# Layer-norm statistics split between VectorE and GpSimd, and a new order for the g products and for the first pair's row sums and quotient in the step plan

A Trainium2 kernel in raw Bass, reviewed for correctness before it was run.

## The reference

~~~python
import numpy as np
import jax
import jax.numpy as jnp
def _softmax(x, axis=-1):
    return jax.nn.softmax(x, axis=axis)
def _gelu(x):
    return jax.nn.gelu(x, approximate=True)
def _silu(x):
    return jax.nn.silu(x)
def _sigmoid(x):
    return jax.nn.sigmoid(x)
def _layernorm(x, axis=-1, eps=1e-05):
    m = jnp.mean(x, axis=axis, keepdims=True)
    v = jnp.var(x, axis=axis, keepdims=True)
    return (x - m) / jnp.sqrt(v + eps)
def _scatter_add(tgt, idx, src, axis=0):
    return tgt.at[idx].add(src)
def _segment_sum(src, seg, n):
    return jax.ops.segment_sum(src, seg, n)
kernel_name = 'mk_xattn_ffn_d1_seqx_r8_e2d1ea'
def setup_inputs(seed: int=0):
    np.random.seed(seed)
    _w = jnp.asarray
    def _rec_inputs():
        import jax
        import jax.numpy as jnp
        _rk = jax.random.key(seed)
        x = -0.000125 + 0.9999 * jax.random.normal(jax.random.fold_in(_rk, 1), (4, 256, 128), jnp.float32)
        _lenS = 256 - jax.random.randint(jax.random.fold_in(_rk, 7), (4,), 0, max(1, 256 // 4) + 1, jnp.int32)
        _lenS2 = 1601 - jax.random.randint(jax.random.fold_in(_rk, 8), (4,), 0, max(1, 1601 // 4) + 1, jnp.int32)
        _ctx_768P = jax.random.normal(jax.random.fold_in(_rk, 11), (4, 16, 96), jnp.float32)
        _ctx_768c = jax.random.dirichlet(jax.random.fold_in(_rk, 511), 0.3 * jnp.ones((16,), jnp.float32), (4, 1601))
        _ctx_768t = jnp.einsum('bsk,bkd->bsd', _ctx_768c, _ctx_768P)
        _ctx_768t = _ctx_768t * jax.lax.rsqrt(jnp.mean(jnp.square(_ctx_768t)) + 1e-12) * 0.953939
        ctx_768 = 0.00272024 + 0.999456 * (_ctx_768t + 0.3 * jax.random.normal(jax.random.fold_in(_rk, 611), (4, 1601, 96), jnp.float32))
        return (x, ctx_768)
    x, ctx_768 = _rec_inputs()
    def _L0_xattn_setup():
        import jax, jax.numpy as jnp
        import numpy as np
        QUERY_DIM = 128
        CONTEXT_DIM = 96
        HEADS = 8
        DIM_HEAD = 64
        INNER = HEADS * DIM_HEAD
        key = jax.random.key(seed)
        ks = jax.random.split(key, 7)
        B, S, L = (8, 512, 77)
        x = jax.random.normal(ks[0], (B, S, QUERY_DIM), dtype=jnp.float32)
        context = jax.random.normal(ks[1], (B, L, CONTEXT_DIM), dtype=jnp.float32)
        Wq = jax.random.normal(ks[2], (QUERY_DIM, INNER), dtype=jnp.float32) * QUERY_DIM ** (-0.5)
        Wk = jax.random.normal(ks[3], (CONTEXT_DIM, INNER), dtype=jnp.float32) * CONTEXT_DIM ** (-0.5)
        Wv = jax.random.normal(ks[4], (CONTEXT_DIM, INNER), dtype=jnp.float32) * CONTEXT_DIM ** (-0.5)
        Wo = jax.random.normal(ks[5], (INNER, QUERY_DIM), dtype=jnp.float32) * INNER ** (-0.5)
        bo = jax.random.normal(ks[6], (QUERY_DIM,), dtype=jnp.float32) * 0.01
        return {'x': x, 'context': context, 'Wq': Wq, 'Wk': Wk, 'Wv': Wv, 'Wo': Wo, 'bo': bo}
    _L0_xattn_all = _L0_xattn_setup()
    _L0_xattn_in = {k: v for k, v in _L0_xattn_all.items() if k in ('Wq', 'Wk', 'Wv', 'Wo', 'bo')}
    del _L0_xattn_all
    def _L0_ffn_setup():
        import jax, jax.numpy as jnp
        import numpy as np
        D = 128
        H = 256
        E = 8
        TOP_K = 2
        N_SHARED = 1
        B, S = (2, 128)
        key = jax.random.key(seed)
        ks = jax.random.split(key, 12)
        sc = 0.02
        return {'hidden': jax.random.normal(ks[0], (B, S, D), jnp.float32), 'router_w': jax.random.normal(ks[1], (D, E), jnp.float32) * sc, 'router_b': jnp.zeros((E,), jnp.float32), 'sw1': jax.random.normal(ks[2], (D, H), jnp.float32) * sc, 'sb1': jnp.zeros((H,), jnp.float32), 'sw2': jax.random.normal(ks[3], (H, D), jnp.float32) * sc, 'sb2': jnp.zeros((D,), jnp.float32), 'rw1': jax.random.normal(ks[4], (E, D, H), jnp.float32) * sc, 'rb1': jnp.zeros((E, H), jnp.float32), 'rw2': jax.random.normal(ks[5], (E, H, D), jnp.float32) * sc, 'rb2': jnp.zeros((E, D), jnp.float32)}
    _L0_ffn_all = _L0_ffn_setup()
    _L0_ffn_in = {k: v for k, v in _L0_ffn_all.items() if k in ('router_w', 'router_b', 'sw1', 'sb1', 'sw2', 'sb2', 'rw1', 'rb1', 'rw2', 'rb2')}
    del _L0_ffn_all
    return {'x': x, 'ctx_768': ctx_768, 'L0_xattn_Wq': _L0_xattn_in['Wq'], 'L0_xattn_Wk': _L0_xattn_in['Wk'], 'L0_xattn_Wv': _L0_xattn_in['Wv'], 'L0_xattn_Wo': _L0_xattn_in['Wo'], 'L0_xattn_bo': _L0_xattn_in['bo'], 'L0_ffn_router_w': _L0_ffn_in['router_w'], 'L0_ffn_router_b': _L0_ffn_in['router_b'], 'L0_ffn_sw1': _L0_ffn_in['sw1'], 'L0_ffn_sb1': _L0_ffn_in['sb1'], 'L0_ffn_sw2': _L0_ffn_in['sw2'], 'L0_ffn_sb2': _L0_ffn_in['sb2'], 'L0_ffn_rw1': _L0_ffn_in['rw1'], 'L0_ffn_rb1': _L0_ffn_in['rb1'], 'L0_ffn_rw2': _L0_ffn_in['rw2'], 'L0_ffn_rb2': _L0_ffn_in['rb2']}
def reference(x, ctx_768, L0_xattn_Wq, L0_xattn_Wk, L0_xattn_Wv, L0_xattn_Wo, L0_xattn_bo, L0_ffn_router_w, L0_ffn_router_b, L0_ffn_sw1, L0_ffn_sb1, L0_ffn_sw2, L0_ffn_sb2, L0_ffn_rw1, L0_ffn_rb1, L0_ffn_rw2, L0_ffn_rb2):
    import jax
    import jax.numpy as jnp
    def _L0_xattn_ref(x, context, Wq, Wk, Wv, Wo, bo):
        import jax, jax.numpy as jnp
        import numpy as np
        QUERY_DIM = 128
        CONTEXT_DIM = 96
        HEADS = 8
        DIM_HEAD = 64
        INNER = HEADS * DIM_HEAD
        B, S, _ = x.shape
        L = context.shape[1]
        scale = DIM_HEAD ** (-0.5)
        q = (x @ Wq).reshape(B, S, HEADS, DIM_HEAD).transpose(0, 2, 1, 3)
        k = (context @ Wk).reshape(B, L, HEADS, DIM_HEAD).transpose(0, 2, 1, 3)
        v = (context @ Wv).reshape(B, L, HEADS, DIM_HEAD).transpose(0, 2, 1, 3)
        attn = jnp.einsum('bhsd,bhld->bhsl', q, k) * scale
        attn = jax.nn.softmax(attn, axis=-1)
        out = jnp.einsum('bhsl,bhld->bhsd', attn, v)
        out = out.transpose(0, 2, 1, 3).reshape(B, S, INNER)
        return out @ Wo + bo
    def _L0_ffn_ref(hidden, router_w, router_b, sw1, sb1, sw2, sb2, rw1, rb1, rw2, rb2):
        import jax, jax.numpy as jnp
        import numpy as np
        D = 128
        H = 256
        E = 8
        TOP_K = 2
        N_SHARED = 1
        B, S = (2, 128)
        b, s, d = hidden.shape
        T = b * s
        flat = hidden.reshape(T, d)
        router_logits = flat @ router_w + router_b
        router_probs = jax.nn.softmax(router_logits, axis=-1)
        topk_probs, topk_idx = jax.lax.top_k(router_probs, TOP_K)
        weights = jnp.zeros_like(router_probs).at[jnp.arange(T)[:, None], topk_idx].add(topk_probs)
        sh = jax.nn.gelu(flat @ sw1 + sb1, approximate=False)
        shared_out = (sh @ sw2 + sb2) / N_SHARED
        h1 = jax.nn.gelu(jnp.einsum('td,edh->teh', flat, rw1) + rb1[None], approximate=False)
        expert_out = jnp.einsum('teh,ehd->ted', h1, rw2) + rb2[None]
        mixed = jnp.einsum('ted,te->td', expert_out, weights)
        return (shared_out + mixed).reshape(b, s, d)
    x = x + _L0_xattn_ref(_layernorm(x, axis=-1), ctx_768, L0_xattn_Wq, L0_xattn_Wk, L0_xattn_Wv, L0_xattn_Wo, L0_xattn_bo)
    x = x + _L0_ffn_ref(_layernorm(x, axis=-1), L0_ffn_router_w, L0_ffn_router_b, L0_ffn_sw1, L0_ffn_sb1, L0_ffn_sw2, L0_ffn_sb2, L0_ffn_rw1, L0_ffn_rb1, L0_ffn_rw2, L0_ffn_rb2)
    return x
_drawn_inputs = setup_inputs
def setup_inputs(seed=0):
    import zlib
    import numpy as np
    out = dict(_drawn_inputs(seed))
    spreads = {'L0_ffn_router_b': (0.0, 0.77),
     'L0_ffn_sb1': (0.0, 0.575),
     'L0_ffn_sb2': (0.0, 0.1),
     'L0_ffn_rb1': (0.0, 0.8),
     'L0_ffn_rb2': (0.0, 0.393)}
    factors = {'L0_xattn_bo': 5.94, 'L0_ffn_router_w': 3.061, 'L0_ffn_rw1': 7.461, 'L0_ffn_rw2': 6.647}
    for name, (base, spread) in spreads.items():
        noise = np.random.default_rng([zlib.crc32(name.encode()), seed]).standard_normal(out[name].shape)
        drawn = base * np.exp(spread * noise) if base else spread * noise
        out[name] = jnp.asarray(drawn.astype(out[name].dtype))
    for name, factor in factors.items():
        out[name] = (out[name] * factor).astype(out[name].dtype)
    return out
~~~

## The kernel before

This version passed the check below.

Parts that the change does not touch are left out, as marked.

~~~python
from contextlib import ExitStack
import concourse.bass as bass
from concourse import mybir
P = 128
WARM = 13
REST_0 = 8
REST_1 = 7
REST_2 = 6
TOP = 2
RING = 4
SCORE_BANKS = 3
LAG = 2
LEAD = 2.5
SLOTS = 7
ALU = mybir.AluOpType
ACT = mybir.ActivationFunctionType
F32 = mybir.dt.float32
F32R = mybir.dt.float32r
AX = mybir.AxisListType
LN_EPS = 1e-5
def key_units(chunks):
    return [list(range(c, min(c + 2, chunks))) for c in range(0, chunks, 2)]
PE_US = {"scores": 0.7, "v": 0.7, "values": 0.43, "max": 0.19, "g": 0.71, "shift": 0.44, "sums": 0.43, "y": 1.75,
         "yt": 0.22, "xt": 0.22, "xn": 0.5, "router": 1.35, "wrow": 0.44}
DVE_US = {"max": 0.51, "g": 1.45, "shift": 0.72, "y": 0.5, "yt": 1.8, "xt": 0.95,
          "xn": 1.5, "router": 0.5, "rank": 2.6, "wrow": 0.7, "stats": 1.3, "quotient": 1.2, "add": 1.2}
EXP_US, COPY_US, TILING_US, HOP_US, ADDED_US = 0.6, 0.6, 0.2, 0.08, 3.0
def plan(batches, pairs, chunks, heads_per_pair, tiles, blocks, halves, experts):
    units = key_units(chunks)
    n_units = len(units)
    order = [(b, p) for b in range(batches) for p in range(pairs)]
    tasks = [("g", 0, 0)]
    n_v0 = 0
    for n, (b, p) in enumerate(order):
        maxima = [("max", b, p, i, t, k) for i in range(heads_per_pair) for t in range(tiles)
                  for k in range(blocks)]
        put = {}
        if n == 1:
            put.update({3: ("stats", 1), 6: ("stats", 2), 9: ("stats", 3)})
        if n == 2:
            put.update({3: ("normal", 1), 5: ("normal", 2), 7: ("normal", 3), 9: ("xn", 0), 11: ("xn", 1)})
        if n and n + 1 < len(order):
            put[len(maxima) - 3] = ("g",) + order[n + 1]
        for m, task in enumerate(maxima):
            tasks.append(task)
            if n == 0 and m >= 3 and m % 2:
                tasks.append(("v0", n_v0))
                n_v0 += 1
            if m in put:
                tasks.append(put[m])
        if n == 0:
            tasks.insert(8, ("m", 1))
            rest = [("v0", c) for c in range(n_v0, chunks)]
            tasks += rest[:2] + [("shift", b, p)] + rest[2:-2] + [("g",) + order[1]] + rest[-2:]
            start = len(tasks)
    last_max = {t[1:3]: n + 1 for n, t in enumerate(tasks) if t[0] == "max"}
    shifts = order[1:]
    behind = {(1, 2): [("ring", ("y",))], (3, 2): [("ring", ("yt",))], (5, 2): [("norm",)],
              (2, 3): [("ring", ("xt",))], (3, 3): [("ring", ("router",)), ("exp",)],
              (4, 3): [("rank",), ("best",)], (3, 6): [("ring", ("wrow",))]}
    main, held = [], []
    for n, (b, p) in enumerate(order):
        for u, unit in enumerate(units):
            for j, c in enumerate(unit):
                if p == 0 and b:
                    main.append(("ring", ("v", b, c)))
                main.append(("scores", (b, p, u, j)))
                if n and u < 2 and j == 1:
                    main.append(("quotient", order[n - 1] + (u,)))
            if p == 0 and b + 1 < batches and 0 < u <= blocks:
                main.append(("ctx", (b + 1, u - 1)))
            held += [("values", (b, p, u, j)) for j in range(len(unit))]
            if (b, p) == order[-2]:
                main += [("w2", e) for e in range(experts) if e * n_units // experts == u]
            for ago in (2, 3, 6):
                if n < ago:
                    continue
                qb, qp = order[n - ago]
                half = (qb + 1) * halves // batches - 1
                for x in behind.get((u, ago), []):
                    name = x[1][0] if x[0] == "ring" else x[0]
                    if qp == pairs - 1 and name in ("y", "yt", "xt"):
                        main.append(("ring", (name, qb)))
                    elif qp == pairs - 1 and name == "norm":
                        main.append((name, qb))
                    elif qp == pairs - 1 and (qb + 1) % (batches // halves) == 0:
                        main.append(("ring", (name, half)) if x[0] == "ring" else (name, half))
        main += held + [("sums", (b, p))] * (n + 1 < len(order))
        held = []
    def event(task):
        return task if task[0] in ("v0", "stats", "normal", "m") else ("ring", task)
    out, done = [event(t) for t in tasks[:start]], start
    pe = dve = act = 0.0
    free, exp_end, max_end, shift_end = [0.0] * RING, {}, {}, {}
    n_exp = 0
    index = {w: n for n, w in enumerate(order)}
    split = {0}
    def ready(task):
        return max_end.get(task[1:3], 0.0) if task[0] == "shift" else 0.0
    def put(x):
        nonlocal pe, dve, act
        out.append(x)
        name, w = x[1][0] if x[0] == "ring" else x[0], x[1]
        if x[0] == "ring":
            pe = max(pe, free[-RING], ready(w)) + PE_US[name]
            if name == "v":
                act = max(act, pe + HOP_US) + COPY_US
                free.append(act + HOP_US)
                return
        if name == "sums" and x[0] != "ring":
            pe += PE_US[name]
            return
        if name in DVE_US:
            dve = max(dve, pe + HOP_US) + DVE_US[name] if x[0] == "ring" else dve + DVE_US[name]
        if x[0] == "ring":
            free.append(dve + HOP_US)
        if name == "max":
            max_end[w[1:3]] = dve + 0.3
        if name == "shift":
            shift_end[w[1:3]] = dve + HOP_US
    last, apart = None, 0
    v_at = [i for i, x in enumerate(main) if x[0] == "ring" and x[1][0] == "v"] + [len(main) + 9]
    for i, x in enumerate(main):
        kind, w = x
        if v_at[0] <= i:
            v_at.pop(0)
            apart = 0
        if kind == "scores" or kind == "values" and last != "values":
            need = last_max[w[:2]] if kind == "scores" else 0
            n = index[w[0], w[1]] + (w[2] + 1) / n_units + LEAD
            while done < len(tasks) or shifts:
                if shifts and last_max[shifts[0]] <= done:
                    task = ("shift",) + shifts[0]
                    must = kind == "scores" and w[:2] == shifts[0] or last_max[shifts[0]] + 8 <= done
                    if must or max(max_end[shifts[0]], free[-RING]) <= pe and not (v_at[0] - i < 8 and apart):
                        put(("ring", task))
                        apart += 1
                        shifts.pop(0)
                        continue
                if done == len(tasks):
                    break
                task = tasks[done]
                pair = task[1] * pairs + task[2] if len(task) > 2 else 0
                at = free[-RING] if event(task)[0] == "ring" else pe
                if done >= need and (at > pe or pair > n or task[0] == "max" and task[1] not in split):
                    break
                if done >= need and v_at[0] - i < 8 and apart and event(task)[0] == "ring":
                    break
                apart += event(task)[0] == "ring"
                put(event(task))
                done += 1
        if kind == "scores":
            pe = max(pe, shift_end.get((w[0], w[1]), 0.0), exp_end.get(n_exp - SCORE_BANKS, 0.0)) + PE_US["scores"]
            act = max(act, pe + HOP_US) + EXP_US
            exp_end[n_exp] = act + HOP_US
            n_exp += 1
            out.append(x)
        elif kind == "values":
            if last != "values":
                pe += TILING_US
                dve = max(dve, pe + ADDED_US) + DVE_US["add"]
            pe += PE_US["values"]
            out.append(x)
        else:
            put(x)
            if kind == "ctx" and w[1] == blocks - 1:
                split.add(w[0])
        last = kind
    return out
def expert_order(half, experts):
    return [experts] + list(range(experts)) if half == 0 else list(range(experts)) + [experts]
def plan_experts(experts, chunks, halves, last_pair):
    b = last_pair[0]
    last = halves - 1
    per = (experts + 1) * chunks
    parts = [(None,)] * last + [(0, 1)]
    amid = {0: [("sums", last_pair), ("quotient", last_pair + (0,)), ("quotient", last_pair + (1,))], 2: [("ring", ("y", b))], 4: [("ring", ("xt", b))],
            5: [("ring", ("router", last)), ("exp", last)], 6: [("rank", last), ("best", last)], 8: [("ring", ("wrow", last))]}
    behind = {2: [("ring", ("yt", b))], 3: [("norm", b)]}
    out, n, waiting, weighted = [], 0, [], []
    for h in range(halves):
        for turn, e in enumerate(expert_order(h, experts)):
            new = list(range(n, n + chunks))
            out += [("first", i) for i in new]
            if e < experts:
                out.append(("ring", ("spread", h, e)))
            out += [("weigh", i) for i in new if e < experts]
            if h == 0:
                out += amid.get(turn, [])
            out += [("split", i) for i in weighted]
            weighted = new
            waiting.append(new)
            if len(waiting) > LAG:
                out += [("second", (i, part)) for i in waiting.pop(0) for part in parts[i // per]]
            if h and turn == LAG - 1:
                out.append(("out", (h - 1, None)))
            if h and turn == LAG:
                out.append(("ring", ("back", h - 1, None)))
            if h == 0:
                out += behind.get(turn, [])
            n += chunks
    out += [("split", i) for i in weighted]
# ... lines 203 to 207 left out
def build(nc, x, ctxT, WqkT, Wv, Wo, bo, router_w, router_b, sw1, sb1, sw2, sb2, rw1, rb1, rw2, rb2, out):
    B, S, D = x.shape
    C, L = ctxT.shape[1:]
    INNER = Wv.shape[1]
    E, _, H = rw1.shape
    DH = 64
    HEADS = INNER // DH
    PAIRS = HEADS // 2
    T = S // P
    NT = B * T
    FULL = L // P
    REST = L - FULL * P
    CH = FULL + 1
    UNITS = key_units(CH)
    NU = len(UNITS)
    ROWC = C
    BLOCKS = 4
    BW = -(-L // BLOCKS)
    BW += BW % 2
    SCALE = float(DH) ** -0.5
    NE = E + 1
    HK = H // P
    HALF = 512
    NHALF = B * S // HALF
    TH = HALF // P
    WLO = 32
# ... lines 234 to 240 left out
    O_BANK = 7
# ... lines 242 to 257 left out
    with ExitStack() as ctx:
        def sb(name, shape, dt=F32):
            return ctx.enter_context(nc.sbuf_tensor(name, shape, dt))
        def sem(name):
            return ctx.enter_context(nc.semaphore(name))
# ... lines 263 to 330 left out
        HID = (B * PAIRS * NU - NU) % SLOTS
        hid = probs[:, HID:HID + 2].rearrange("p a b c -> p (a b) c")
        HIDW = (HID + 2) % SLOTS
# ... lines 334 to 336 left out
        SPLITS = hid_hi.shape[1]
# ... lines 338 to 341 left out
        ps = ctx.enter_context(nc.psum_tensor("ps", [P, 8, 512], F32))
# ... lines 343 to 350 left out
        HB = 3
# ... lines 352 to 410 left out
        NI = len(items)
        LAST_LO = NI - 2 * HK
# ... lines 413 to 416 left out
        LAST_UNIT = B * PAIRS * NU
        LAST_PAIR = (B - 1, PAIRS - 1)
        HID_UNITS = LAST_UNIT - NU + 2
        HID_SUMS = (B * PAIRS - 1) * (NU - 1) + HID_UNITS - (LAST_UNIT - NU) - 1
        assert HID + 2 <= SLOTS and HIDW + 4 <= SLOTS and (HID_UNITS - 1) % SLOTS == HID + 1
        def adds(pair, u):
            return "dve" if u == NU - 1 or pair >= B * PAIRS - 2 or pair == B * PAIRS - 3 and u >= 4 else "pool"
        def add_probabilities(ops, engine, then_own, w):
            b, p, u, _ = w
            n, pair = unit_no(b, p, u), b * PAIRS + p
# ... lines 427 to 432 left out
            if u == 1:
                if pair >= 2:
                    engine.wait_ge(sums_filled, pair - 1)
                ops.tensor_tensor(acc, probs[:, (n - 1) % SLOTS], pr, ALU.add).then_inc(summed, 1)
            elif u < NU - 1:
                ops.tensor_tensor(acc, acc, pr, ALU.add).then_inc(summed, 1)
            else:
                then_own(ops.tensor_tensor(acc[:, 0], acc[:, 0], acc[:, 1], ALU.add))
                ops.tensor_tensor(acc[0:REST, 0], acc[0:REST, 0], pr[0:REST, 0], ALU.add).then_inc(summed, 1)
        @block.sync
        def _(sp):
            xv = x_sb[:].rearrange("p (b j) d -> p b (j d)", j=T)
            xd = x.rearrange("b (p j) d -> p b (j d)", j=T)
            def load_ctx(b):
                if b:
                    sp.wait_ge(ctx_lo_ready, BLOCKS * b)
                for i in range(1 if b else BLOCKS):
                    cs = slice(0, L) if b else quarter(i)
                    sp.dma_start(ctx_raw[:, cs], ctxT[b][:, cs]).then_inc(s_ctx[b] if b else s_ctx0[i], 16)
            sp.dma_start(xv[:, 0:1], xd[:, 0:1]).then_inc(s_x0, 16)
# ... lines 453 to 486 left out
        @block.gpsimd
        def _(pool):
            g = nc.gpsimd
            done = [0]
            def own(ins):
                done[0] += 1
                ins.then_inc(pool_done, 1)
            def then_own(ins):
                own(ins)
                pool.wait_ge(pool_done, done[0])
            def inverse_roots(tiles, round_no):
                pool.wait_ge(var_ready, round_no)
                if round_no == 1:
                    g.tensor_tensor(rstd[:, tiles], veps[:, tiles], neg_half[:, tiles], ALU.pow).then_inc(rstd_ready, 1)
                    return
                then_own(g.tensor_tensor(rstd[:, tiles], veps[:, tiles], neg_half[:, tiles], ALU.pow))
                g.tensor_tensor(shift[:, tiles], mv[:, tiles, 0], rstd[:, tiles], ALU.mult).then_inc(rstd_ready, 1)
            own(g.memset(ones[:], 1.0))
            own(g.memset(neg_half[:], -0.5))
            then_own(g.memset(ident[:], 0.0))
            g.affine_select(out=ident[:], in_=ident[:], compare_op=ALU.not_equal, fill=1.0, base=0,
                            pattern=[[-1, P]], channel_multiplier=1).then_inc(consts_ready, 1)
            own(g.memset(b2_rows[:], 0.0))
            then_own(g.memset(neg_max[:], 0.0))
            inverse_roots(slice(0, T), 1)
            def low_part(b, i):
                pool.wait_ge(ctx_hi_ready, BLOCKS * b + i + 1)
                cs = quarter(i)
                g.tensor_tensor(ctxT_lo[:, b % 2, cs], ctx_raw[:, cs], ctxT_hi[0:C, b % 2, cs].bitcast(F32),
                                ALU.subtract).then_inc(ctx_lo_ready, 1)
            low_part(0, 0)
            pool.wait_ge(s_wv, 16)
            pool.wait_ge(wv_hi_ready, 1)
            g.tensor_tensor(wv_lo[:], wv_sb, wv_hi[:].bitcast(F32), ALU.subtract).then_inc(w_split, 1)
            for i in range(1, BLOCKS):
                low_part(0, i)
            g.memset(ctxT_hi[C:C + 1, :, :].bitcast(F32), 1.0).then_inc(consts_ready, 1)
            pool.wait_ge(consts_ready, 2)
            then_own(g.memset(selectf[:], 0.0))
            for base in (0, -WLO):
                then_own(g.affine_select(out=selectf[:], in_=selectf[:], compare_op=ALU.not_equal, fill=1.0,
                                         base=base, pattern=[[-1, E]], channel_multiplier=1))
            g.tensor_copy(select[:], selectf[:]).then_inc(consts_ready, 1)
# ... lines 530 to 532 left out
            own(g.tensor_copy(w1_hi[:], w1_sb))
            then_own(g.tensor_copy(rw_hi[:], rw_sb[:]))
            g.tensor_tensor(w1_lo[:], w1_sb, w1_hi[:].bitcast(F32), ALU.subtract).then_inc(w_split, 1)
            g.tensor_tensor(rw_lo[:], rw_sb[:], rw_hi[:].bitcast(F32), ALU.subtract).then_inc(w_split, 1)
            pool.wait_ge(setup_filled, 3)
            g.memset(wrow, 0.0).then_inc(wrow_zero, 1)
            pool.wait_ge(wrow_zero, 1)
            g.memset(wrow[:, :, E:E + 1], 1.0).then_inc(wrow_zero, 1)
            pool.wait_ge(w_split, 3)
            pool.wait_ge(wrow_zero, 2)
            for kind, w in steps:
                if kind == "ctx":
                    low_part(*w)
                if kind == "best" and w < NHALF - 1:
                    pool.wait_ge(ranked, w + 1)
                    then_own(g.tensor_tensor(weight[:], rprob[:, :, 0:E], low[:, :, 0:E], ALU.subtract))
                    then_own(g.tensor_copy(w_hi[:], weight[:]))
                    hi = w_hi[:].bitcast(F32)
                    wr = wrow[:, w * TH:(w + 1) * TH, :]
                    g.tensor_copy(wr[:, :, 0:E], hi)
                    g.tensor_tensor(wr[:, :, WLO:WLO + E], weight[:], hi, ALU.subtract).then_inc(w_ready, 1)
                if kind == "w2":
                    pool.wait_ge(w2_hi_ready, w + 1)
                    g.tensor_tensor(w2_lo(w), w2_sb[:, w], w2_hi[:, w].bitcast(F32), ALU.subtract
                                    ).then_inc(w2_split, 1)
                if kind == "stats":
                    inverse_roots(slice(w * T, w * T + T), w + 1)
                if kind == "ring" and w[0] == "yt":
                    inverse_roots(slice(w[1] * T, w[1] * T + T), B + w[1] + 1)
                if kind == "split":
                    if w >= LAST_LO:
# ... lines 564 to 567 left out
                    g.tensor_tensor(hid_lo[:, w % SPLITS, :], activations(w), hid_hi[:, w % SPLITS, :].bitcast(F32),
                                    ALU.subtract).then_inc(hid_lo_ready, 1)
                if kind == "scores" and w[3] == 0 and adds(w[0] * PAIRS + w[1], w[2]) == "pool":
                    add_probabilities(g, pool, then_own, w)
        @block.scalar
        def _(act):
            def high_part(b, i):
# ... lines 575 to 578 left out
                nc.scalar.copy(ctxT_hi[0:C, b % 2, cs], ctx_raw[:, cs]).then_inc(ctx_hi_ready, 1)
            def normal(src, tiles, round_no):
                act.wait_ge(rstd_ready, round_no)
                for t in tiles:
                    ins = nc.scalar.activation(xn[:, t, :], src[:, t, :], ACT.Identity, bias=shift[:, t:t + 1],
# ... lines 584 to 595 left out
            for kind, w in steps:
# ... lines 597 to 604 left out
                elif kind == "norm":
                    if w == 0:
                        act.wait_ge(*taken(("xn", 1)))
                    normal(x1, range(w * T, (w + 1) * T), B + w + 1)
                elif kind == "ring" and w[0] == "v":
# ... lines 610 to 623 left out
                elif kind == "scores":
# ... lines 625 to 628 left out
                    if n >= SLOTS and j == 0:
                        act.wait_ge(values_done, n - SLOTS + 1)
                        pair, uu = (n - SLOTS) // NU, (n - SLOTS) % NU
                        act.wait_ge(summed, pair * (NU - 1) + max(uu, 1))
                    rows = P if UNITS[u][j] < FULL else REST
                    nc.scalar.activation(probs[0:rows, n % SLOTS, j, :], s_bank(chunk_no(*w))[0:rows, :], ACT.Exp,
# ... lines 635 to 671 left out
        def _(dve):
            v = nc.vector
            count = [0]
            def then_own(ins):
                count[0] += 1
                ins.then_inc(dve_done, 1)
                dve.wait_ge(dve_done, count[0])
            def halves(hi, lo, src, signal):
                then_own(v.tensor_copy(hi, src))
                v.tensor_tensor(lo, src, hi.bitcast(F32), ALU.subtract).then_inc(signal, 1)
            def moments(src, tiles):
                for t in tiles:
                    ins = v.bn_stats(stats[:, t, :], src[:, t, :])
                then_own(ins)
                for t in tiles:
                    ins = v.bn_aggr(mv[:, t, :], stats[:, t, :])
                then_own(ins)
                ts = slice(tiles[0], tiles[-1] + 1)
                v.tensor_scalar(mv[:, ts, 0], mv[:, ts, 0], -1.0, None, ALU.mult)
                v.tensor_scalar(veps[:, ts], mv[:, ts, 1], LN_EPS, None, ALU.add).then_inc(var_ready, 1)
            def quotient(b, p, i):
                pair, q = b * PAIRS + p, slice(i * P, i * P + P)
                dve.wait_ge(sums_filled, pair + 1)
                v.reciprocal(rden[:, q], sums_bank[:, q]).then_inc(rden_ready, 1)
                dve.wait_ge(rden_ready, 2 * pair + i + 1)
                v.tensor_tensor(oT[:, b % 2, p, q], o_bank[:, q], rden[:, q], ALU.mult).then_inc(sums_taken, 1)
            dve.wait_ge(s_x0, 16)
            moments(x_sb, range(T))
            dve.wait_ge(rstd_ready, 1)
            for t in range(T):
                ins = v.tensor_scalar(xn[:, t, :], x_sb[:, t, :], mv[:, t, 0:1], rstd[:, t:t + 1],
                                      ALU.add, ALU.mult)
            ins.then_inc(xn0_ready, 1)
            dve.wait_ge(first_ready, 1)
            hi, lo, src = m_parts(0)
            v.tensor_tensor(lo, src, hi.bitcast(F32), ALU.subtract).then_inc(setup_taken, 1)
            dve.wait_ge(first_ready, 2)
            v.tensor_tensor(xnT_lo[:, 0:S], ps[:, 7, 0:S], xnT_hi[:, 0:S].bitcast(F32), ALU.subtract
                            ).then_inc(setup_taken, 1)
            for kind, w in steps:
                if kind == "m":
                    dve.wait_ge(first_ready, 3)
                    hi, lo, src = m_parts(1)
                    v.tensor_tensor(lo, src, hi.bitcast(F32), ALU.subtract).then_inc(setup_taken, 1)
                if kind == "scores" and w[3] == 1 and adds(w[0] * PAIRS + w[1], w[2]) == "dve":
                    add_probabilities(v, dve, then_own, w)
                if kind == "values" and w[2:] == (0, 0):
                    add_probabilities(v, dve, then_own, (w[0], w[1], NU - 1, 0))
                if kind == "quotient":
                    quotient(*w)
                if kind == "ring" and w[0] != "v":
                    k = ring_no[w]
                    src = ring(k)
                    dve.wait_ge(ring_filled, k + 1)
                    b = w[1]
                    if w[0] == "xn":
                        t0 = T + 4 * b
                        t1 = min(t0 + 4, NT)
# ... lines 730 to 733 left out
                    elif w[0] == "g":
                        hs = slice(2 * w[2], 2 * w[2] + 2)
                        gv = src[0:C, :].rearrange("p (h s) -> p h s", h=2)
                        hi = g_hi[0:C, b % 2, hs, :]
                        v.tensor_copy(hi, gv).then_inc(g_hi_ready, 1)
                        dve.wait_ge(g_hi_ready, b * PAIRS + w[2] + 1)
                        v.tensor_tensor(g_lo[:, b % 2, hs, :], gv, hi.bitcast(F32), ALU.subtract
                                        ).then_inc(ring_taken, 1)
                    elif w[0] == "max":
                        _, b, p, i, t, blk = w
                        v.tensor_reduce(maxes[:, p % 2, i * T + t, blk:blk + 1], src[:, 0:BW], AX.X,
                                        ALU.max).then_inc(ring_taken, 1)
                        if (i, t, blk) == (1, T - 1, BLOCKS - 1):
                            dve.wait_ge(*taken(w))
                            v.tensor_reduce(neg_max[:, p % 2, :, C], maxes[:, p % 2, :, :], AX.X, ALU.max,
                                            negate=True).then_inc(max_ready, 1)
                    elif w[0] == "shift":
                        p = w[2]
                        v.tensor_copy(g_hi[C:C + 1, b % 2, 2 * p:2 * p + 2, :],
                                      src[C:C + 1, :].rearrange("p (h s) -> p h s", h=2)).then_inc(ring_taken, 1)
                    elif w[0] == "y":
                        v.tensor_scalar(yT[:], src[:, 0:S], biasT[:, NE * HK:NE * HK + 1], None,
                                        ALU.add).then_inc(ring_taken, 1)
                    elif w[0] == "yt":
                        tiles = range(b * T, (b + 1) * T)
                        v.tensor_tensor(x1[:, b * T:(b + 1) * T, :], src[:, 0:T * D].rearrange("p (t d) -> p t d", t=T),
                                        x_sb[:, b * T:(b + 1) * T, :], ALU.add).then_inc(ring_taken, 1)
                        dve.wait_ge(*taken(w))
                        moments(x1, tiles)
                    elif w[0] == "xt":
                        halves(xnT_hi[:, b * S:(b + 1) * S], xnT_lo[:, b * S:(b + 1) * S], src[:, 0:S], ring_taken)
                    elif w[0] == "router":
                        if b == 0:
                            dve.wait_ge(s_rw, 32)
                        v.tensor_tensor(logit[:], src[:, 0:TH * E].rearrange("p (t e) -> p t e", e=E),
                                        rb_sb[:].unsqueeze(1).to_broadcast([P, TH, E]), ALU.add).then_inc(ring_taken, 1)
                        dve.wait_ge(*taken(w))
                        ins = v.tensor_reduce(neg_lmax[:], logit[:], AX.X, ALU.max, negate=True)
                        if b < NHALF - 1:
                            ins.then_inc(logit_ready, 1)
                            continue
                        then_own(ins)
                        v.tensor_tensor(logit[:], logit[:], neg_lmax[:].unsqueeze(2).to_broadcast([P, TH, E]), ALU.add
                                        ).then_inc(logit_ready, 1)
                    elif w[0] == "back":
                        t = tokens(*w[1:])
                        t0, t1 = t.start // P, t.stop // P
                        v.tensor_tensor(out_sb[:, t0:t1, :], src[:, 0:(t1 - t0) * P].rearrange("p (t d) -> p t d", d=D),
                                        x1[:, t0:t1, :], ALU.add).then_inc(out_ready, 1)
                    elif w[0] == "wrow":
                        v.tensor_copy(wT[:, b * HALF:(b + 1) * HALF], src).then_inc(ring_taken, 1)
                elif kind == "rank":
                    dve.wait_ge(lexp_ready, w + 1)
                    then_own(v.tensor_reduce(lsum[:], lexp[:], AX.X, ALU.add))
                    then_own(v.reciprocal(rsum[:], lsum[:]))
                    if w == 0:
                        dve.wait_ge(consts_ready, 4)
                    else:
                        dve.wait_ge(w_ready, w)
                    then_own(v.tensor_tensor(rprob[:, :, 0:E], lexp[:], rsum[:].unsqueeze(2).to_broadcast([P, TH, E]),
                                             ALU.mult))
                    for t in range(TH):
                        ins = v.max(top8[:, t, :], rprob[:, t, 0:E])
                    then_own(ins)
                    then_own(v.memset(top8[:, :, TOP:8], -1.0))
                    for t in range(TH):
                        ins = v.match_replace(low[:, t, 0:E + 8 - TOP], top8[:, t, :], rprob[:, t, 0:E + 8 - TOP], 0.0)
                    ins.then_inc(ranked, 1)
                elif kind == "best" and w == NHALF - 1:
                    dve.wait_ge(ranked, w + 1)
                    dve.wait_ge(wrow_zero, 2)
                    then_own(v.tensor_tensor(weight[:], rprob[:, :, 0:E], low[:, :, 0:E], ALU.subtract))
                    then_own(v.tensor_copy(w_hi[:], weight[:]))
                    hi = w_hi[:].bitcast(F32)
                    wr = wrow[:, w * TH:(w + 1) * TH, :]
                    v.tensor_copy(wr[:, :, 0:E], hi)
                    v.tensor_tensor(wr[:, :, WLO:WLO + E], weight[:], hi, ALU.subtract).then_inc(w_ready, 1)
                elif kind == "stats":
                    dve.wait_ge(s_x, 16)
                    moments(x_sb, range(w * T, w * T + T))
                elif kind == "weigh":
                    n, (h, e, k) = w, items[w]
                    dve.wait_ge(hid_ready, n + 1)
                    dve.wait_ge(ring_filled, ring_no[("spread", h, e)] + 1)
                    if weighed[n] == 1:
                        dve.wait_ge(values_done, LAST_UNIT)
                        dve.wait_ge(summed, B * PAIRS * (NU - 1))
                    if n >= 8:
                        dve.wait_ge(hid_lo_ready, n - 7)
                    v.tensor_tensor(hid_w[:, n % 8, :], ring(ring_no[("spread", h, e)]), hid[:, n % 4, :],
                                    ALU.mult).then_inc(hidw_ready, 1)
                elif kind == "split":
                    n = w
                    if n >= LAST_LO:
                        dve.wait_ge(hid_hi_ready, n + 1)
                        if n == LAST_LO:
                            dve.wait_ge(hid_lo_ready, n)
                        v.tensor_tensor(hid_lo[:, n % SPLITS, :], activations(n),
                                        hid_hi[:, n % SPLITS, :].bitcast(F32), ALU.subtract
                                        ).then_inc(hid_lo_ready, 1)
                elif kind == "out":
# ... lines 835 to 841 left out
        def _(pe):
            mm, turn = nc.tensor.matmul, nc.tensor.transpose
            idr = ident[:]
            def three(dst, a_hi, a_lo, b_hi, b_lo, start=True, stop=True):
                mm(dst, a_hi, b_hi, start=start, stop=False)
                mm(dst, a_hi, b_lo, start=False, stop=False)
                return mm(dst, a_lo, b_hi, start=False, stop=stop)
            def keep_awake(n):
                for _ in range(n):
# ... lines 851 to 853 left out
            def product_of_weights(i):
                for p in ((0,), range(1, PAIRS))[i]:
                    for r in range(2):
                        rows, j = slice(DH * r, DH * r + DH), p - i
                        ins = mm(ps[:, 2 * i + r, j * C:(j + 1) * C], wqT[rows, p, :], wkT[rows, p, :],
                                 start=True, stop=True)
# ... lines 860 to 865 left out
            for t in range(T):
                ins = turn(ps[:, 7, t * P:(t + 1) * P], xn[:, t, :], idr)
            ins.then_inc(setup_filled, 1)
            keep_awake(REST_1)
            def ring_free(k):
                if ring_last[k] is not None:
                    pe.wait_ge(*taken(ring_list[ring_last[k]]))
            def row_sums(b, p):
# ... lines 874 to 879 left out
            for kind, w in steps:
                if kind == "sums":
                    row_sums(*w)
                if kind == "ring":
# ... lines 884 to 897 left out
                    elif w[0] == "g":
                        if b == 0:
                            pe.wait_ge(setup_taken, 3 if w[2] else 2)
                        if b and w[2] == 0:
                            pe.wait_ge(*taken(("xn", 1)))
                        for i in range(2):
                            h = 2 * w[2] + i
# ... lines 905 to 939 left out
                    elif w[0] == "router":
                        pe.wait_ge(w_split, 3)
                        pe.wait_ge(*taken(("xt", (b + 1) * B // NHALF - 1)))
                        for t in range(TH):
                            q = slice((b * TH + t) * P, (b * TH + t + 1) * P)
# ... lines 945 to 955 left out
                    elif w[0] == "spread":
                        h, e = w[1:]
                        pe.wait_ge(*taken(("wrow", h)))
                        ins = mm(dst, select[:, e:e + 1].to_broadcast([P, P]), wT[:, h * HALF:(h + 1) * HALF],
                                 start=True, stop=True)
# ... lines 961 to 967 left out
                elif kind == "scores":
# ... lines 969 to 974 left out
                    if j == 0:
                        if u == 0 and p == 0:
                            pe.wait_ge(ctx_lo_ready, BLOCKS * (b + 1))
                        pe.wait_ge(*taken(("shift", b, p)))
                    if n >= SCORE_BANKS:
                        pe.wait_ge(probs_ready, n - SCORE_BANKS + 1)
# ... lines 981 to 1017 left out
                elif kind == "first":
# ... lines 1019 to 1022 left out
                    if n >= HB:
                        pe.wait_ge(hid_ready, n - HB + 1)
                    pe.wait_ge(*taken(("xt", (h + 1) * B // NHALF - 1)))
                    q = slice(h * HALF, (h + 1) * HALF)
                    ks = slice(k * P, (k + 1) * P)
                    three(ps[:, n % HB, :], w1_hi[:, e, ks], w1_lo[:, e, ks], xnT_hi[:, q], xnT_lo[:, q]
                          ).then_inc(h_ready, 1)
                elif kind == "second":
# ... lines 1031 to 1034 left out
                    if n % per == 0:
# ... lines 1036 to 1039 left out
                        if h:
                            pe.wait_ge(outT_taken, h)
                        pe.wait_ge(*taken(("wrow", h)))
                        mm(acc, b2_rows[:], wT[:, q].bitcast(F32), start=True, stop=False)
                    pe.wait_ge(hid_lo_ready, n + 1)
# ... lines 1045 to 1051 left out
_INS = ["x", "ctx_T", "WqkT", "L0_xattn_Wv", "L0_xattn_Wo", "L0_xattn_bo",
        "L0_ffn_router_w", "L0_ffn_router_b", "L0_ffn_sw1", "L0_ffn_sb1", "L0_ffn_sw2", "L0_ffn_sb2",
        "L0_ffn_rw1", "L0_ffn_rb1", "L0_ffn_rw2", "L0_ffn_rb2"]
def kernel(**inputs):
# ... lines 1056 to 1066 left out
    for name in _INS:
        a = _np.ascontiguousarray(given[name])
        arrays[f"in_{name}_dram"] = a
        args.append(nc.dram_tensor(f"in_{name}_dram", a.shape, _mybir.dt.from_np(a.dtype), kind="ExternalInput").ap())
    shape = inputs["x"].shape
    out = nc.dram_tensor("out_0_dram", shape, _mybir.dt.from_np(_np.dtype("float32")), kind="ExternalOutput").ap()
# ... lines 1073 to 1076 left out
~~~

## The change

The change takes work off VectorE in the attention phase. The small statistics arithmetic after `bn_aggr` (adding epsilon, negating the shift) moves to GpSimd for every layer-norm round but the first, and the cost model is lowered to match. The `g` product of the next pair is planned in the middle of the current pair's maxima, so that its two-part eviction finishes before the next pair's maxima need it. The first pair's row sums and quotient are put off until the fourth and fifth units of the second pair, and the planner learns when a `g` result is ready before it releases a `max`.

~~~diff
--- before.py
+++ after.py
@@ -21,10 +21,10 @@
 def key_units(chunks):
     return [list(range(c, min(c + 2, chunks))) for c in range(0, chunks, 2)]
 PE_US = {"scores": 0.7, "v": 0.7, "values": 0.43, "max": 0.19, "g": 0.71, "shift": 0.44, "sums": 0.43, "y": 1.75,
          "yt": 0.22, "xt": 0.22, "xn": 0.5, "router": 1.35, "wrow": 0.44}
-DVE_US = {"max": 0.51, "g": 1.45, "shift": 0.72, "y": 0.5, "yt": 1.8, "xt": 0.95,
-          "xn": 1.5, "router": 0.5, "rank": 2.6, "wrow": 0.7, "stats": 1.3, "quotient": 1.2, "add": 1.2}
+DVE_US = {"max": 0.51, "g": 1.45, "shift": 0.72, "y": 0.5, "yt": 1.4, "xt": 0.95,
+          "xn": 1.5, "router": 0.5, "rank": 2.6, "wrow": 0.7, "stats": 1.0, "quotient": 1.2, "add": 1.2}
 EXP_US, COPY_US, TILING_US, HOP_US, ADDED_US = 0.6, 0.6, 0.2, 0.08, 3.0
 def plan(batches, pairs, chunks, heads_per_pair, tiles, blocks, halves, experts):
     units = key_units(chunks)
     n_units = len(units)
@@ -39,9 +39,9 @@
             put.update({3: ("stats", 1), 6: ("stats", 2), 9: ("stats", 3)})
         if n == 2:
             put.update({3: ("normal", 1), 5: ("normal", 2), 7: ("normal", 3), 9: ("xn", 0), 11: ("xn", 1)})
         if n and n + 1 < len(order):
-            put[len(maxima) - 3] = ("g",) + order[n + 1]
+            put[len(maxima) // 2 - 1] = ("g",) + order[n + 1]
         for m, task in enumerate(maxima):
             tasks.append(task)
             if n == 0 and m >= 3 and m % 2:
                 tasks.append(("v0", n_v0))
@@ -64,10 +64,12 @@
             for j, c in enumerate(unit):
                 if p == 0 and b:
                     main.append(("ring", ("v", b, c)))
                 main.append(("scores", (b, p, u, j)))
-                if n and u < 2 and j == 1:
-                    main.append(("quotient", order[n - 1] + (u,)))
+                if n and (u, j) in (((4, 0), (4, 1)) if n == 1 else ((0, 1), (1, 1))):
+                    main.append(("quotient", order[n - 1] + ((u, j) in ((4, 1), (1, 1)),)))
+            if (n, u) == (1, 3):
+                main.append(("sums", order[0]))
             if p == 0 and b + 1 < batches and 0 < u <= blocks:
                 main.append(("ctx", (b + 1, u - 1)))
             held += [("values", (b, p, u, j)) for j in range(len(unit))]
             if (b, p) == order[-2]:
@@ -84,15 +86,15 @@
                     elif qp == pairs - 1 and name == "norm":
                         main.append((name, qb))
                     elif qp == pairs - 1 and (qb + 1) % (batches // halves) == 0:
                         main.append(("ring", (name, half)) if x[0] == "ring" else (name, half))
-        main += held + [("sums", (b, p))] * (n + 1 < len(order))
+        main += held + [("sums", (b, p))] * (0 < n < len(order) - 1)
         held = []
     def event(task):
         return task if task[0] in ("v0", "stats", "normal", "m") else ("ring", task)
     out, done = [event(t) for t in tasks[:start]], start
     pe = dve = act = 0.0
-    free, exp_end, max_end, shift_end = [0.0] * RING, {}, {}, {}
+    free, exp_end, max_end, shift_end, g_end = [0.0] * RING, {}, {}, {}, {}
     n_exp = 0
     index = {w: n for n, w in enumerate(order)}
     split = {0}
     def ready(task):
@@ -113,8 +115,10 @@
         if name in DVE_US:
             dve = max(dve, pe + HOP_US) + DVE_US[name] if x[0] == "ring" else dve + DVE_US[name]
         if x[0] == "ring":
             free.append(dve + HOP_US)
+        if name == "g":
+            g_end[w[1:3]] = dve - DVE_US["g"] / 2 + HOP_US
         if name == "max":
             max_end[w[1:3]] = dve + 0.3
         if name == "shift":
             shift_end[w[1:3]] = dve + HOP_US
@@ -141,8 +145,10 @@
                     break
                 task = tasks[done]
                 pair = task[1] * pairs + task[2] if len(task) > 2 else 0
                 at = free[-RING] if event(task)[0] == "ring" else pe
+                if task[0] == "max":
+                    at = max(at, g_end.get(task[1:3], 0.0))
                 if done >= need and (at > pe or pair > n or task[0] == "max" and task[1] not in split):
                     break
                 if done >= need and v_at[0] - i < 8 and apart and event(task)[0] == "ring":
                     break
@@ -498,10 +504,12 @@
                 pool.wait_ge(var_ready, round_no)
                 if round_no == 1:
                     g.tensor_tensor(rstd[:, tiles], veps[:, tiles], neg_half[:, tiles], ALU.pow).then_inc(rstd_ready, 1)
                     return
+                then_own(g.tensor_scalar(veps[:, tiles], mv[:, tiles, 1], LN_EPS, None, ALU.add))
                 then_own(g.tensor_tensor(rstd[:, tiles], veps[:, tiles], neg_half[:, tiles], ALU.pow))
-                g.tensor_tensor(shift[:, tiles], mv[:, tiles, 0], rstd[:, tiles], ALU.mult).then_inc(rstd_ready, 1)
+                then_own(g.tensor_tensor(shift[:, tiles], mv[:, tiles, 0], rstd[:, tiles], ALU.mult))
+                g.tensor_scalar(shift[:, tiles], shift[:, tiles], -1.0, None, ALU.mult).then_inc(rstd_ready, 1)
             own(g.memset(ones[:], 1.0))
             own(g.memset(neg_half[:], -0.5))
             then_own(g.memset(ident[:], 0.0))
             g.affine_select(out=ident[:], in_=ident[:], compare_op=ALU.not_equal, fill=1.0, base=0,
@@ -684,24 +692,22 @@
                     ins = v.bn_stats(stats[:, t, :], src[:, t, :])
                 then_own(ins)
                 for t in tiles:
                     ins = v.bn_aggr(mv[:, t, :], stats[:, t, :])
-                then_own(ins)
-                ts = slice(tiles[0], tiles[-1] + 1)
-                v.tensor_scalar(mv[:, ts, 0], mv[:, ts, 0], -1.0, None, ALU.mult)
-                v.tensor_scalar(veps[:, ts], mv[:, ts, 1], LN_EPS, None, ALU.add).then_inc(var_ready, 1)
+                return ins
             def quotient(b, p, i):
                 pair, q = b * PAIRS + p, slice(i * P, i * P + P)
                 dve.wait_ge(sums_filled, pair + 1)
                 v.reciprocal(rden[:, q], sums_bank[:, q]).then_inc(rden_ready, 1)
                 dve.wait_ge(rden_ready, 2 * pair + i + 1)
                 v.tensor_tensor(oT[:, b % 2, p, q], o_bank[:, q], rden[:, q], ALU.mult).then_inc(sums_taken, 1)
             dve.wait_ge(s_x0, 16)
-            moments(x_sb, range(T))
+            then_own(moments(x_sb, range(T)))
+            v.tensor_scalar(veps[:, 0:T], mv[:, 0:T, 1], LN_EPS, None, ALU.add).then_inc(var_ready, 1)
             dve.wait_ge(rstd_ready, 1)
             for t in range(T):
                 ins = v.tensor_scalar(xn[:, t, :], x_sb[:, t, :], mv[:, t, 0:1], rstd[:, t:t + 1],
-                                      ALU.add, ALU.mult)
+                                      ALU.subtract, ALU.mult)
             ins.then_inc(xn0_ready, 1)
             dve.wait_ge(first_ready, 1)
             hi, lo, src = m_parts(0)
             v.tensor_tensor(lo, src, hi.bitcast(F32), ALU.subtract).then_inc(setup_taken, 1)
@@ -758,9 +764,9 @@
                         tiles = range(b * T, (b + 1) * T)
                         v.tensor_tensor(x1[:, b * T:(b + 1) * T, :], src[:, 0:T * D].rearrange("p (t d) -> p t d", t=T),
                                         x_sb[:, b * T:(b + 1) * T, :], ALU.add).then_inc(ring_taken, 1)
                         dve.wait_ge(*taken(w))
-                        moments(x1, tiles)
+                        moments(x1, tiles).then_inc(var_ready, 1)
                     elif w[0] == "xt":
                         halves(xnT_hi[:, b * S:(b + 1) * S], xnT_lo[:, b * S:(b + 1) * S], src[:, 0:S], ring_taken)
                     elif w[0] == "router":
                         if b == 0:
@@ -809,9 +815,9 @@
                     v.tensor_copy(wr[:, :, 0:E], hi)
                     v.tensor_tensor(wr[:, :, WLO:WLO + E], weight[:], hi, ALU.subtract).then_inc(w_ready, 1)
                 elif kind == "stats":
                     dve.wait_ge(s_x, 16)
-                    moments(x_sb, range(w * T, w * T + T))
+                    moments(x_sb, range(w * T, w * T + T)).then_inc(var_ready, 1)
                 elif kind == "weigh":
                     n, (h, e, k) = w, items[w]
                     dve.wait_ge(hid_ready, n + 1)
                     dve.wait_ge(ring_filled, ring_no[("spread", h, e)] + 1)
~~~

## The check

The check is the build for the chip, then a run in the instruction-level simulator with its race detector on. The run must end, and the outputs must be finite and agree with the reference within bounds. The ways it can end:

A. it passes
B. a data race: two accesses to the same memory (SBUF, PSUM or DRAM) that nothing orders, a PSUM bank conflict among them
C. a semaphore race: a wait that different increments can meet, or an increment or clear that is not ordered with a wait and can change what the wait sees
D. deadlock or hang: instructions wait on each other for ever, whether the build finds the cycle, the simulator stops, or the run times out
E. NaN or inf turns up in an output or on the way
F. wrong values: finite, but they differ from the reference by more than the check allows
G. a read of memory that was never written or still holds another tile's data, or an access out of bounds
H. the build refuses the kernel: no space, an operand or instruction that the hardware rules do not allow, or a check of the builder such as low-precision accumulation
I. the chip stops the program with an error

## The review, before the run

**Step plan, the place of least trust.** `maxima` has `heads_per_pair * tiles * blocks` entries. The `max` handler ends at `(i, t, blk) == (1, T - 1, BLOCKS - 1)` with T = 2 and BLOCKS = 4, so the count is 2·2·4 = 16.

The old key `len(maxima) - 3` was 13, which was free in every pair. The new key `len(maxima) // 2 - 1` is 7.

- For n = 1 the dictionary holds 3, 6 and 9, so 7 is free.
- For n = 2 it holds `7: ("normal", 3)`. The next statement, `put[...] = ("g",) + order[n + 1]`, runs after the update and replaces that entry with `("g", 0, 3)`.

No other line shown emits `("normal", 3)`, so the event is lost from `steps`.

**What depends on it.** `normal` on ScalarE writes `xn` tiles 2-3, 4-5 and 6-7 for batches 1, 2 and 3. The ring step `("xn", 1)` starts at `t0 = T + 4 * b` = 6 and transposes tiles 6 and 7, which before this ring step only the lost step writes.

The PE wait is in an omitted line. The earlier version passed the race detector, so that wait must have covered the third normalisation. With only two normalisations it stays one signal short.

Later signals cannot rescue it. ScalarE's first `norm` is held by `act.wait_ge(*taken(("xn", 1)))`, which needs VectorE to evict that ring slot, which needs PE to fill it. PE is in order and stops. VectorE then stops at `ring_filled`, and `g` for (1, 0) waits on `taken(("xn", 1))` as well. The engines wait on each other for ever. If the wait were instead derived from the shortened plan, PE would read `xn` bytes that were never written.

**Deferred sums and quotient.** PE emits `("sums", order[0])` after unit 3's scores of pair 1. VectorE's quotients follow at (4, 0) and (4, 1), before pair 1's values reuse `o_bank`. Sums are emitted for n = 0 at the new place, for n = 1..14 at the end of the pair, and for the last pair in `plan_experts`, so each pair gets one. The Boolean index gives slices 0:128 and 128:256 and `rden_ready` targets 1 and 2.

One doubt is `summed`. Pair 0 contributes five GpSimd increments and one from VectorE. GpSimd can now reach pair 1's u = 1 before `sums` of pair 0 is issued. The wait for six is sound if the omitted part of `add_probabilities` chains every add to the previous one. The in-place `acc` makes that likely.

**Accumulator reuse.** Pair 2's u = 1 waits for `sums_filled` 1, which is still filled earlier in PE order. Safe.

**Statistics handoff.** `var_ready` counts one from the prologue, three from `stats` and four from `yt`, which match rounds 1 to 8. Each `moments` result of `stats` and `yt` carries its increment on the last `bn_aggr`. On GpSimd, `veps`, `rstd` and `shift` are chained by `then_own`, and only the last operation raises `rstd_ready`. The in-place negation follows a wait. Safe.

**Signs.** Round 1 now subtracts the raw mean with `ALU.subtract`. Later rounds form mean·rstd and multiply by -1. Both give (x - m)·rstd. Safe.

**Reuse of `mv`.** The `yt` statistics overwrite tiles that GpSimd read earlier. For batches 1 and 2 the order runs through `rstd_ready`, `normal`, the `xn` transposes and VectorE's eviction. Batch 3 loses that link along with its `normal`.

**g buffers and ring.** `g_hi` is doubled by batch parity, and a `g` at most a few pairs ahead does not meet the scores that read the same heads of the same half. `g` for (1, 0) is still planned after the `xn` steps. Safe.

**Shapes and instructions.** No new PSUM operand goes to GpSimd; `mv`, `veps` and `shift` are used as SBUF tensors. Safe.

Chances: A 4, B 2, C 4, D 80, E 2, F 2, G 4, H 1, I 1.

Forecast: D.

## The result

The version deadlocked.

~~~text
DeadlockException: Deadlock detected!
simulate(): machine quiescent with 31 timeline(s) still parked — deadlock:
  core 0 I-1774: parked on SemWait { wait: SyncWait { sync_type: semaphore, id: 139, ant_name: Some("ring_filled"), wait_mode: sem_ge_imm, wait_value: Some(52), wait_reg: None }, receive_overhead_ns: 7 }
  core 0 I-1775: parked on DeviceAcquire { device: Engine { engine: DVE, component: WAIT_STAGE }, role: OTHER, parts: DeviceParts { mask: 65535, mode: 0 } }
  core 0 I-1777: parked on DeviceAcquire { device: Engine { engine: DVE, component: WAIT_STAGE }, role: OTHER, parts: DeviceParts { mask: 65535, mode: 0 } }
  core 0 I-1779: parked on DeviceAcquire { device: Engine { engine: DVE, component: WAIT_STAGE }, role: OTHER, parts: DeviceParts { mask: 65535, mode: 0 } }
  core 0 I-1781: parked on DeviceAcquire { device: Engine { engine: DVE, component: WAIT_STAGE }, role: OTHER, parts: DeviceParts { mask: 65535, mode: 0 } }
  core 0 I-1783: parked on DeviceAcquire { device: Engine { engine: DVE, component: WAIT_STAGE }, role: OTHER, parts: DeviceParts { mask: 65535, mode: 0 } }
  core 0 I-1785: parked on DeviceAcquire { device: Engine { engine: DVE, component: WAIT_STAGE }, role: OTHER, parts: DeviceParts { mask: 65535, mode: 0 } }
  core 0 I-1787: parked on DeviceAcquire { device: Engine { engine: DVE, component: WAIT_STAGE }, role: OTHER, parts: DeviceParts { mask: 65535, mode: 0 } }
  core 0 I-1789: parked on DeviceAcquire { device: Engine { engine: DVE, component: WAIT_STAGE }, role: OTHER, parts: DeviceParts { mask: 65535, mode: 0 } }
  core 0 I-1797: parked on DeviceAcquire { device: Engine { engine: DVE, component: ISSUE_QUEUE }, role: OTHER, parts: DeviceParts { mask: 65535, mode: 0 } }
  core 0 I-190: parked on SemWait { wait: SyncWait { sync_type: semaphore, id: 145, ant_name: Some("probs_ready"), wait_mode: sem_ge_imm, wait_value: Some(17), wait_reg: None }, receive_overhead_ns: 35 }
  core 0 I-192: parked on DeviceAcquire { device: Engine { engine: Pool, component: WAIT_STAGE }, role: OTHER, parts: DeviceParts { mask: 65535, mode: 0 } }
  core 0 I-3272: parked on DeviceAcquire { device: Engine { engine: PE, component: WAIT_STAGE }, role: OTHER, parts: DeviceParts { mask: 65535, mode: 0 } }
  core 0 I-3272: parked on SemWait { wait: SyncWait { sync_type: semaphore, id: 137, ant_name: Some("xn_ready"), wait_mode: sem_ge_imm, wait_value: Some(3), wait_reg: None }, receive_overhead_ns: 29 }
  core 0 I-3273: parked on DeviceAcquire { device: Engine { engine: PE, componen
~~~

## The repair

A later version passed the same check. Against the failing version:

~~~diff
--- before.py
+++ after.py
@@ -32,19 +32,19 @@
     tasks = [("g", 0, 0)]
     n_v0 = 0
     for n, (b, p) in enumerate(order):
         maxima = [("max", b, p, i, t, k) for i in range(heads_per_pair) for t in range(tiles)
                   for k in range(blocks)]
         put = {}
         if n == 1:
             put.update({3: ("stats", 1), 6: ("stats", 2), 9: ("stats", 3)})
         if n == 2:
-            put.update({3: ("normal", 1), 5: ("normal", 2), 7: ("normal", 3), 9: ("xn", 0), 11: ("xn", 1)})
+            put.update({2: ("normal", 1), 4: ("normal", 2), 6: ("normal", 3), 9: ("xn", 0), 11: ("xn", 1)})
         if n and n + 1 < len(order):
             put[len(maxima) // 2 - 1] = ("g",) + order[n + 1]
         for m, task in enumerate(maxima):
             tasks.append(task)
             if n == 0 and m >= 3 and m % 2:
                 tasks.append(("v0", n_v0))
                 n_v0 += 1
             if m in put:
                 tasks.append(put[m])
~~~

## Why

**The fault.** The `plan` function puts extra steps between the maxima through a dictionary `put` keyed by position. For n = 2 it holds `7: ("normal", 3)`. The next statement is now `put[len(maxima) // 2 - 1] = ("g",) + order[n + 1]`. There are 2·2·4 = 16 maxima, so its key is 7, and the assignment replaces the entry without any message. The old key was 13, which no other entry used. For n = 1 the other keys are 3, 6 and 9, so only n = 2 collides.

No other line shown creates `("normal", 3)`. All engines walk the same `steps`, so ScalarE never gets the instruction that normalises tiles 6 and 7. PE still has the step `("xn", 1)`, which begins at tile T + 4 = 6.

**The message, by count.** Ring steps come in this order, taking ring numbers to follow the plan (the numbering line is left out):

- Pair 0: `g` for pair 0, 16 maxima, the shift, and `g` for pair 1, which makes 19.
- Pair 1: 16 maxima, `g` for pair 2, and the shift, which brings it to 37. The planner forces this shift at the latest when eight further tasks have been issued.
- Pair 2: maxima 0 to 11, `g` for pair 3 after maximum 7, `("xn", 0)` after 9 and `("xn", 1)` after 11, which brings it to 52.

No `v` ring step comes earlier, since those begin with batch 1. VectorE waits `ring_filled` ≥ k + 1, so its parked value of 52 is exactly `("xn", 1)`. PE is parked on `xn_ready` ≥ 3, which fits a wait for three normalisations when the plan holds two. GpSimd is parked on `probs_ready` ≥ 17, which is the 13 chunks of pair 0 plus the four of pair 1's first two units. PE had therefore not got far into pair 1's scores, and GpSimd waits downstream of it.

**Code order.** The waiter is PE at `("xn", 1)`. The step that should signal stood before it, after maximum 7, and no longer exists. The next use of the helper `normal` on ScalarE is `norm` for batch 0. It comes later in the plan, behind `act.wait_ge(*taken(("xn", 1)))`. That wait needs VectorE to evict the slot PE cannot fill. So PE waits for a signal that nothing before it gives, VectorE waits for PE, and any later signal from `norm` waits for VectorE.

**The repair.** It moves the normalisations to keys 2, 4 and 6 and leaves `g` at 7. Six distinct keys then remain for n = 2, and all three `normal` steps precede `xn` at 9 and 11. The move from 7 to 6 is what restores the lost step. Moving 3 to 2 and 5 to 4 looks like even spacing; moving only the third entry to 6 should be enough (not run). This is a cure, because the missing work is done again. No wait is weakened.

The statistics arithmetic on GpSimd, the deferred `sums` and quotients, the `g_end` term and the cost figures stay as they were, and the later version passes with them. They have nothing to do with the failure.

**Not settled.** The line that increments `xn_ready` and PE's wait on it are left out, and the tool text is cut off before ScalarE's parked instruction can be read. The value of `xn_ready` at the stop is not printed; 2 is inferred.

## On a chip

It would hang on a chip as well: PE's queue would wait for an increment that no instruction in the program can give before it. The Trainium skill's "Debugging Trainium Hangs" page lists an unsatisfiable set of semaphore waits among the causes of kernel-level hangs, and the rest follows from the code.

## The review in hindsight

The forecast was right, and so was the cause. The deciding step was to turn `len(maxima) // 2 - 1` into a number, 16 // 2 - 1 = 7, and to compare it with the keys already in the dictionary for each n. That showed an overwrite at n = 2 only.

The second step was to ask whether a later signal could make up the missing one. The wait `act.wait_ge(*taken(("xn", 1)))` in front of `norm` answered it, and this separated a deadlock from a late or stale read. The parked values `xn_ready` 3 and `ring_filled` 52 agree with that account.

The doubt about `summed` after the deferred row sums was left open with "likely". The passing later version, which keeps those lines, raises no objection there.

## What to carry to other kernels

When a schedule is built by assigning into a dictionary by position, compute every key with the real sizes and look for collisions whenever a key or formula changes, since a second assignment drops a step without an error. Then count producer steps in the finished plan against the value each consumer waits for. If one is missing, check whether any later signal can arrive without first passing through the stuck consumer; if none can, the result is a hang.
